# Layer-normed 32-head attention plus routed low-rank experts, one output projection

A Trainium2 kernel in raw Bass, and a series of changes to it. Each change is traced through the code, then its result is given.

`project_inputs` normalises `x`, splits it and the weights into float32r high and low parts, and stores queries, keys, values and expert activations to DRAM scratch. `attend` walks 32 heads of 16 key tiles: for later heads `scores` finds the row maxima, the negated maxima are loaded into row `PACK` of `qp[s]` against ones in row `PACK` of `kp[s]`, and `scores_t` then feeds the exponentials. Keys and queries rotate through three slots; the slot of head 0 is `qk0`, which lies over the freed `ehi`. `project_output` multiplies the stored context and expert rows by `w2` and adds the bias and `x`. Each engine runs its own program, and explicit semaphores order them all.

## The inputs

The reference program's inputs, by name, type and shape:

~~~text
L0_attn_x: float32 [1, 2048, 1024]
L0_attn_attn_qkvw: float32 [1024, 3072]
L0_attn_attn_qkvb: float32 [3072]
L0_attn_attn_ow: float32 [1024, 1024]
L0_attn_attn_ob: float32 [1024]
L0_ffn_A_w: float32 [512, 1024]
L0_ffn_B_w: float32 [1024, 512]
L0_ffn_Wq_w: float32 [16, 1024]
L0_ffn_keys: float32 [64, 16]
~~~

## The kernel

This version passes the check below. Parts that the changes do not touch are left out, as marked.

~~~python
from contextlib import ExitStack
import concourse.bass as bass
from concourse import mybir
F32 = mybir.dt.float32
F32R = mybir.dt.float32r
ALU = mybir.AluOpType
ACT = mybir.ActivationFunctionType
AX_X = mybir.AxisListType.X
P = 128
T = 2048
D = 1024
HEADS = 32
HD = D // HEADS
SCALE = HD ** -0.5
EPS = 1e-5
KT = D // P
TT = T // P
NQ = 512
QB = T // NQ
CHUNK = NQ // P
EXPERTS = 64
RANK = 8
BOTTLENECK = EXPERTS * RANK
ROUTER = 16
SCALING = 2.0
LOWEST = -3.0e38
ROUTER_BLOCK = 0
QK_BLOCKS = 2 * D // P
Z_BLOCKS = BOTTLENECK // P
Z0 = 1 + QK_BLOCKS
BLOCKS = Z0 + Z_BLOCKS
WROW = KT * P + 1
WSLOT = (KT * P // HD + 1) * HD
V_TILES = 8
V_GROUPS = (D // NQ) * (TT // V_TILES)
V_STEPS = V_GROUPS * KT
V_SLOTS = 4
PACK = 3 * HD
BASE_TILE = 0
CHAIN_TILES = [3, 6, 9, 12, 14]
POOL_TILES = [1, 2, 4, 5, 7, 8, 10, 11, 13, 15]
POOL_ORDER = [2, 3, 4, 5, 6, 7, 8, 9, 10, 11, 12, 13, 15, 14]
LAST_CHAIN_TILES = [3, 6, 9]
LAST_POOL_TILES = [1, 2, 4, 5, 7, 8, 10]
LAST_POOL_ORDER = [2, 3, 4, 5, 6, 7, 8, 9, 10]
LAST_ONES_TILES = [11, 12, 13, 14, 15]
LAST = HEADS - 1
SLOTS = 3
RING = 8
LEAD = 4
TRANSPOSED_AT = TT - LEAD + 1
WIDE_FROM = (HEADS - 2, TT - LEAD)
SUMS_AT, RECIPROCAL_AT = 6, 9
OUT_KT = KT + Z_BLOCKS
READY_KT = OUT_KT - 1
FIRST_KT = 4
EARLY = 6
def wait(eng, sem, value):
    if isinstance(value, int) and value <= 0:
        return
    eng.wait_ge(sem, value)
def project_inputs(nc, x, wcat, wv, vb, keys_t, qk_scr, v_scr, gate_scr, cz_scr, ehi, qk0, part_max0):
    with ExitStack() as ctx:
        def sb(name, shape, dt=F32):
            return ctx.enter_context(nc.sbuf_tensor(name, shape, dt))
        def sem(name):
            return ctx.enter_context(nc.semaphore(name))
        xhi = sb("xhi", [P, KT, T], F32R)
        xlo = sb("xlo", [P, KT, T], F32R)
        wraw = sb("wraw", [P, 2, WSLOT])
        whi = sb("whi", [P, 2, KT * P], F32R)
        wlo = sb("wlo", [P, 2, KT * P], F32R)
        elo = sb("elo", [P, 2, T])
        stage = sb("stage", [P, 2 * T])
        ident = sb("ident", [P, P])
        keys = sb("keys", [ROUTER, EXPERTS])
        vbias = sb("vbias", [P, D])
        stats = sb("stats", [P, CHUNK, 2, 6])
        mv = sb("mv", [P, CHUNK, 2])
# ... lines 80 to 84 left out
        ps = ctx.enter_context(nc.psum_tensor("ps_a", [P, 8, NQ], F32))
# ... lines 86 to 138 left out
        def quarter(blk, nb):
            return 4 * blk + nb + 1
        def product(blk, nb):
            return 2 * nb + blk + 1 if isinstance(blk, int) and blk < 2 else quarter(blk, nb)
        def hi_count(blk, nb):
            return 4 * blk + nb - 3
        def v_slot(w, n):
            r = n % V_SLOTS
            return w[:, 1 - r // 2, r % 2 * NQ:(r % 2 + 1) * NQ]
# ... lines 148 to 153 left out
        QK_STORED = 32 * QK_BLOCKS // 2
        V_STORED = 16 * V_GROUPS
# ... lines 156 to 159 left out
        def pair(i):
            return [(u, 2 * i + u + 1) for u in range(2)]
        qp0, kp0 = (qk0[:, u, :] for u in range(2))
        def maxima0(q):
            return [divmod(n, QB) for n in range(5 * (q - 2), min(5 * (q - 1), QB * TT))] if q >= 2 else []
        def bank0(t, b):
            return 4 + (QB * t + b) % 4
        block = ctx.enter_context(nc.Block())
        @block.sync
        def _(sp):
            def load_w(blk, slot):
                sp.dma_start(wraw[:, slot, 0:WROW], wcat[bass.ds(blk, 1), :, :].rearrange("a p n -> (a p) n")) \
                    .then_inc(w_loaded[slot], 16)
            def load_gates(b, u):
                for r in range(RANK):
                    sp.dma_start(gates[r::RANK, u, :], gate_scr[16 * b:16 * b + 16, :]) \
                        .then_inc(gates_loaded[u], 16)
            def store_qk(blk, u):
                row = (blk - 1) * P
                for part, ev in ((0, ehi), (1, elo)):
                    sp.dma_start(qk_scr[part, bass.ds(row, P), :], ev[:, u, :]).then_inc(stored[u], 16)
            for t in range(CHUNK):
                sp.dma_start(x_in[:, t, :], x[t * P:(t + 1) * P, :]).then_inc(x_loaded[t], 16)
# ... lines 183 to 186 left out
            with sp.Fori(1, QB) as c:
                for t in range(CHUNK):
                    sp.wait_ge(xn_ready, CHUNK * c + t - CHUNK + 1)
                    sp.dma_start(x_in[:, t, :], x[bass.ds((CHUNK * c + t) * P, P), :]).then_inc(x_loaded[t], 16)
            sp.wait_ge(wlo_done, 1)
            load_w(2, 0)
            def after_qk(i):
# ... lines 194 to 206 left out
            def store_v(q):
# ... lines 208 to 210 left out
                sp.dma_start(v_scr[t * P:(t + CHUNK) * P, half * NQ:(half + 1) * NQ].rearrange("(j p) c -> p j c", p=P),
                             v_out[:, CHUNK * (q % 2):CHUNK * (q % 2 + 1), :]).then_inc(stored[q % 2], 16)
            for u, blk in pair(QK_BLOCKS // 2 - 1):
                sp.wait_ge(lo_done, quarter(blk, 3))
# ... lines 215 to 217 left out
            for n in range(V_SLOTS, V_STEPS):
                sp.wait_ge(vlo_done, n - V_SLOTS + 1)
                load_v(n)
                if n == V_SLOTS + 1:
# ... lines 222 to 224 left out
                if n == V_SLOTS + 3:
                    for u in range(2):
                        sp.wait_ge(stored[u], QK_STORED)
                    for row, dst in ((0, qp0), (D, kp0)):
                        for r, hl in enumerate((0, 0, 1) if row == 0 else (0, 1, 0)):
# ... lines 230 to 234 left out
            for u in range(2):
                sp.wait_ge(vlo_done, V_STEPS - 2 + 2 * u)
                load_w(Z0 + u, (u + 1) % 2)
            for q in range(2 * V_GROUPS - 4, 2 * V_GROUPS):
                store_v(q)
            for b in range(Z_BLOCKS):
                blk, u = Z0 + b, b % 2
                sp.wait_ge(lo_done, quarter(blk, 3))
                for half in range(2):
                    c = slice(half * T // 2, (half + 1) * T // 2)
                    sp.dma_start(cz_scr[b * P:(b + 1) * P, c], elo[:, u, c]).then_inc(stored[u], 16)
                if blk + 2 < BLOCKS:
                    load_w(blk + 2, (u + 1) % 2)
                    load_gates(b + 2, u)
            sp.wait_ge(neg0_ready, 1)
            sp.dma_start(qp0[PACK:PACK + 1, :].bitcast(F32), neg_max0[:, :]).then_inc(negmax0_loaded, 16)
            sp.wait_ge(negmax0_loaded, 16)
            for u in range(2):
                sp.wait_ge(stored[u], QK_STORED + V_STORED + 32 * Z_BLOCKS // 2)
        @block.gpsimd
        def _(pool):
            pool.memset(ident[:, :], 0.0).then_inc(ident_done, 1)
            pool.wait_ge(ident_done, 1)
            pool.affine_select(out=ident[:, :], in_=ident[:, :], compare_op=ALU.not_equal, fill=1.0,
                               base=0, pattern=[[-1, P]], channel_multiplier=1).then_inc(ident_done, 1)
            def split(blk, slot):
                pool.wait_ge(whi_done, blk + 1)
                pool.tensor_tensor(wlo[:, slot, :], wraw[:, slot, 0:KT * P], whi[:, slot, :].bitcast(F32),
                                   ALU.subtract).then_inc(wlo_done, 1)
            split(0, 0)
            with pool.Fori(0, QK_BLOCKS // 2) as i:
                for u, blk in pair(i):
                    split(blk, (u + 1) % 2)
            for n in range(V_STEPS):
                pool.wait_ge(vhi_done, n + 1)
                pool.tensor_tensor(v_slot(wlo, n), v_slot(wraw, n), v_slot(whi, n).bitcast(F32), ALU.subtract) \
                    .then_inc(vlo_done, 1)
            for blk in range(Z0, BLOCKS):
                split(blk, blk % 2)
            pool.wait_ge(wlo_done, BLOCKS)
            pool.wait_ge(stored[1], QK_STORED)
            pool.memset(kp0[PACK:PACK + 1, :].bitcast(F32), 1.0).then_inc(ones0_done, 1)
            pool.wait_ge(ones0_done, 1)
        @block.tensor
        def _(pe):
            pe.wait_ge(ident_done, 2)
            def transpose_x(c, half):
                for t in (2 * half, 2 * half + 1):
                    n = CHUNK * c + t
                    pe.wait_ge(xn_ready, n + 1)
                    wait(pe, xlo_done, n - 1)
                    for k in range(KT):
                        last = pe.transpose(ps[:, 4 + 2 * (t % 2) + k // 4, (k % 4) * P:(k % 4 + 1) * P],
                                            xn[:, t, k * P:(k + 1) * P], ident[:, :])
                    last.then_inc(xt_ready, 1)
            def project(slot, nb):
                n = 0
                tk = bass.ds(nb * NQ, NQ)
# ... lines 293 to 299 left out
            def qk_block(u, blk):
                pe.wait_ge(wlo_done, blk + 1)
                for nb in range(QB):
                    wait(pe, lo_done, quarter(blk - 1, nb))
                    project((u + 1) % 2, nb)
            def first_block(blk, c):
                pe.wait_ge(wlo_done, blk + 1)
                if blk == 0:
                    pe.wait_ge(xhi_done, CHUNK * (c + 1))
# ... lines 309 to 335 left out
            for n in range(V_STEPS):
                g, k = divmod(n, KT)
                pe.wait_ge(vlo_done, n + 1)
                for j in range(V_TILES):
                    if k == 0 and g >= 1:
# ... lines 341 to 344 left out
                    for i, (xx, w) in enumerate(((xhi, whi), (xlo, whi), (xhi, wlo))):
                        last = pe.matmul(ps[:, j, :], xx[:, k, t * P:(t + 1) * P], v_slot(w, n),
                                         start=(k == 0 and i == 0), stop=(k == KT - 1 and i == 2))
                    if k == KT - 1:
                        last.then_inc(v_ready, 1)
                if k < KT - 1:
                    last.then_inc(v_ready, 1)
            def maximum0(t, b):
                n = QB * t + b
                if n == 0:
                    pe.wait_ge(kq0_loaded, 16 * 6)
                    pe.wait_ge(v_taken, V_TILES * V_GROUPS)
                wait(pe, max0_free, n - 3)
                pe.matmul(ps[:, bank0(t, b), :], qp0[0:PACK, t * P:(t + 1) * P], kp0[0:PACK, b * NQ:(b + 1) * NQ],
                          start=True, stop=True).then_inc(max0_ready, 1)
            for z in range(Z_BLOCKS):
                blk = Z0 + z
                pe.wait_ge(wlo_done, blk + 1)
                for nb in range(QB):
                    if z == 0:
                        pe.wait_ge(v_taken, V_TILES * (V_GROUPS - 1) + nb + 1)
                    else:
                        pe.wait_ge(lo_done, quarter(blk - 1, nb))
                    left0 = maxima0(QB * z + nb)
# ... lines 369 to 382 left out
        def _(act):
            def round_w(blk, slot, loads):
                act.wait_ge(w_loaded[slot], 16 * loads)
                wait(act, mm_ready, product(blk - 2, 3) if not isinstance(blk, int) or blk >= 2 else 0)
                act.activation(whi[:, slot, :], wraw[:, slot, 0:KT * P], ACT.Copy).then_inc(whi_done, 1)
            def deviation(c, half):
                for t in (2 * half, 2 * half + 1):
# ... lines 390 to 407 left out
            def q_part(u, blk, nb):
                c = slice(nb * NQ, (nb + 1) * NQ)
                act.wait_ge(mm_ready, product(blk, nb))
                act.activation(ehi[:, u, c].bitcast(F32R), ps[:, nb, :], ACT.Identity,
                               bias=wraw[:, (u + 1) % 2, KT * P:WROW]).then_inc(hi_done, 1)
            def round_v(n):
                act.wait_ge(vw_loaded[n % V_SLOTS], 16 * (n // V_SLOTS + 1))
                if n < V_SLOTS:
                    act.wait_ge(mm_ready, product(Z0 - 2 + n // 2, 3))
                else:
                    act.wait_ge(v_ready, v_step(n - V_SLOTS))
                act.activation(v_slot(whi, n), v_slot(wraw, n), ACT.Copy).then_inc(vhi_done, 1)
            for u, blk in pair(0):
                for nb in range(QB):
# ... lines 422 to 427 left out
            with act.Fori(1, QK_BLOCKS // 2 - 1) as i:
                for u, blk in pair(i):
                    act.wait_ge(stored[u], 32 * i)
                    for nb in range(QB):
                        if nb == 1:
                            round_w(blk + 1, u, i + 2)
                        q_part(u, blk, nb)
            for u, blk in pair(QK_BLOCKS // 2 - 1):
                act.wait_ge(stored[u], 32 * (QK_BLOCKS // 2 - 1))
                for nb in range(QB):
                    if nb == 1 and u == 0:
# ... lines 439 to 450 left out
        def _(dve):
# ... lines 452 to 540 left out
            with dve.Fori(1, QK_BLOCKS // 2) as i:
                for u, blk in pair(i):
                    dve.wait_ge(stored[u], 32 * i)
                    rest(u, blk)
            dve.wait_ge(vbias_loaded, 16)
            for n in range(V_GROUPS * V_TILES):
                g, j = divmod(n, V_TILES)
                half = v_place(g)[0]
                dve.wait_ge(v_ready, v_tile(g, j))
                dve.wait_ge(stored[j // CHUNK], QK_STORED + 16 * g)
                dve.tensor_tensor(v_out[:, j, :], ps[:, j, :], vbias[:, half * NQ:(half + 1) * NQ], ALU.add) \
                    .then_inc(v_taken, 1)
            for b in range(Z_BLOCKS):
                blk, u = Z0 + b, b % 2
                dve.wait_ge(stored[u], QK_STORED + V_STORED + 32 * (b // 2))
                dve.wait_ge(gates_loaded[u], 16 * RANK * (b // 2 + 1))
                for nb in range(QB):
# ... lines 558 to 570 left out
def attend(nc, qk_scr, v_scr, recip_scr, cz_scr, w2, w_early, early_loaded, qk0, part_max0, craw, ready_loaded, tail):
    with ExitStack() as ctx:
        def sb(name, shape, dt=F32):
            return ctx.enter_context(nc.sbuf_tensor(name, shape, dt))
        def sem(name):
            return ctx.enter_context(nc.semaphore(name))
# ... lines 577 to 586 left out
        row_max = [sb(f"row_max{s}", [P, TT]) for s in range(2)]
        neg_max = [sb(f"neg_max{s}", [TT, P]) for s in range(2)]
        ones = sb("ones", [P, HD])
        ident = sb("ident_b", [P, P])
        ps = ctx.enter_context(nc.psum_tensor("ps_b", [P, 8, NQ], F32))
        ST_BANKS, RING_BANKS = 3, 4
        RING_BANK, PV_BANK = 3, 7
        ident_done = sem("b_ident_done")
        ones_done = sem("ones_done")
        kq_loaded = [sem(f"kq_loaded{s}") for s in range(SLOTS)]
        v_loaded = [sem(f"v_loaded{s}") for s in range(SLOTS)]
        negmax_loaded = [sem(f"negmax_loaded{s}") for s in range(SLOTS)]
        st_ready = sem("st_ready")
        exp_done = sem("exp_done")
        pv_done = sem("pv_done")
        pool_done = sem("pool_done")
        cleared = sem("cleared")
        chained = [sem("chained0"), sem("chained1")]
        mx_ready = sem("mx_ready")
        mx_free = sem("mx_free")
        rowmax_ready = sem("rowmax_ready")
# ... lines 608 to 610 left out
        sums_taken = sem("sums_taken")
        sums_spread = sem("sums_spread")
        recip_done = sem("recip_done")
        recip_stored = sem("recip_stored")
        recip_loaded = sem("recip_loaded")
        ctx_ready = sem("ctx_ready")
        ctx_stored = [sem("ctx_stored0"), sem("ctx_stored1")]
        def loads(h):
            return h // SLOTS + (1 if h % SLOTS else 0)
        def maxima_at(h, t):
            if h == 0:
                first, count = (6 * (t - 1), 6) if t < 6 else (30 + 5 * (t - 6), 5)
                return [(1 + n // 64, n // QB % TT, n % QB) for n in range(first, first + count)] if t else []
            hn, tn = (h + 1, t + LEAD) if t + LEAD < TT else (h + 2, t + LEAD - TT)
            return [(hn, tn, b) for b in range(QB)] if hn < HEADS else []
        ring_order = []
        for h in range(HEADS):
            for t in range(TT):
                ring_order += [("max", *u) for u in maxima_at(h, t)]
# ... lines 630 to 636 left out
        for u in ring_order:
            maxima_until.append(maxima_until[-1] + (u[0] == "max"))
            ready_until.append(ready_until[-1] + (u[0] != "sum"))
        def ring_bank(u):
            if u == ("sum", LAST, 0, 0):
                u = ("sum", LAST - 1, 0, 0)
            return RING_BANK + ring_place[u] % RING_BANKS
# ... lines 644 to 646 left out
        wide = [(first_wide + i) % ST_BANKS for i in range(ST_BANKS)] + unused
        def st_bank(n):
            if n < first_wide:
                return n % ST_BANKS
            return wide[(n - first_wide) % len(wide)]
# ... lines 652 to 657 left out
        def wait_ring(eng, u):
            if u == ("sum", LAST, 0, 0):
                eng.wait_ge(sums_taken, LAST)
                return
            n = ring_place[u] - RING_BANKS
            if n < 0:
                return
            kind, h = ring_order[n][:2]
            if kind == "max":
                eng.wait_ge(mx_free, maxima_until[n + 1])
            elif kind == "sum":
                eng.wait_ge(sums_taken, h + 1)
            else:
                eng.wait_ge(neg_ready, h)
        def pool_tiles(h):
            return LAST_POOL_TILES if h == LAST else POOL_TILES
# ... lines 674 to 681 left out
        def based(h, t):
            return t == BASE_TILE
        def slot(h, t):
            return ((TT - 1) * h + t - 1) % RING
        def tile(h, t):
# ... lines 687 to 696 left out
        def _(sp):
            def load_keys(h):
                s, row = h % SLOTS, h * HD + D
                for r, hl in enumerate((0, 1, 0)):
                    sp.dma_start(kp[s][r * HD:(r + 1) * HD, :].bitcast(F32), qk_scr[hl, row:row + HD, :]) \
                        .then_inc(kq_loaded[s], 16)
            def load_queries(h):
                s, row = h % SLOTS, h * HD
                for r, hl in enumerate((0, 0, 1)):
                    sp.dma_start(qp[s][r * HD:(r + 1) * HD, :].bitcast(F32), qk_scr[hl, row:row + HD, :]) \
                        .then_inc(kq_loaded[s], 16)
            def load_values(h):
                s = h % SLOTS
                sp.dma_start(vh[s][:, :, :], v_scr[:, h * HD:(h + 1) * HD].rearrange("(t p) c -> p t c", p=P)) \
                    .then_inc(v_loaded[s], 16)
            def load_negmax(h):
                s = h % SLOTS
                sp.wait_ge(neg_ready, h)
                sp.dma_start(qp[s][PACK:PACK + 1, :].bitcast(F32), neg_max[h % 2][:, :]).then_inc(negmax_loaded[s], 16)
            def invert_sums(h):
                sp.wait_ge(sums_taken, h + 1)
                for b in range(QB):
                    sp.dma_start(sums_q[b * HD:(b + 1) * HD, :], sums_b[b * HD:b * HD + 1, :]) \
                        .then_inc(sums_spread, 16)
                sp.wait_ge(recip_done, h + 1)
                sp.dma_start(recip_scr.rearrange("(p c) -> p c", p=P), recip_q[:, :]).then_inc(recip_stored, 16)
                sp.wait_ge(recip_stored, 16 * (h + 1))
                for b in range(QB):
                    sp.dma_start(recip_b[b * HD:(b + 1) * HD, :],
                                 recip_scr[b * NQ:(b + 1) * NQ].partition_broadcast(HD)).then_inc(recip_loaded, 16)
            def store_ctx(h):
                for b in range(QB):
                    sp.wait_ge(ctx_ready, h + 1)
                    sp.dma_start(cz_scr[BOTTLENECK + h * HD:BOTTLENECK + (h + 1) * HD, b * NQ:(b + 1) * NQ],
                                 out_ctx[h % 2][b * HD:(b + 1) * HD, :]).then_inc(ctx_stored[h % 2], 16)
            def load_ready_rows():
                for s in range(2):
# ... lines 734 to 747 left out
            for h in range(HEADS):
                if h >= 1:
                    sp.wait_ge(pv_done, TT * h)
                    if h + 2 < HEADS:
                        load_keys(h + 2)
                    if h >= 2:
                        store_ctx(h - 2)
                    if h == LAST:
                        load_ready_rows()
                    if h + 2 < HEADS:
                        sp.wait_ge(pv_done, TT * h + 4)
                        load_queries(h + 2)
                    invert_sums(h - 1)
                    if h + 2 < HEADS:
                        load_values(h + 2)
                if h < LAST:
                    load_negmax(h + 1)
            store_ctx(LAST - 1)
            for s in range(2):
                sp.wait_ge(ctx_stored[s], 16 * QB * (HEADS // 2 - (LAST % 2 == s)))
            sp.wait_ge(sums_taken, HEADS)
            for b in range(QB):
                sp.dma_start(sums_q[b * HD:(b + 1) * HD, :], sums_b[b * HD:b * HD + 1, :]).then_inc(last_spread, 16)
        @block.gpsimd
        def _(pool):
            pool.memset(ident[:, :], 0.0).then_inc(ident_done, 1)
            pool.wait_ge(ident_done, 1)
            pool.affine_select(out=ident[:, :], in_=ident[:, :], compare_op=ALU.not_equal, fill=1.0,
                               base=0, pattern=[[-1, P]], channel_multiplier=1).then_inc(ident_done, 1)
            pool.memset(ones[:, :], 1.0).then_inc(ones_done, 1)
            for s in range(1, SLOTS):
                pool.wait_ge(ones_done, s)
                pool.memset(kp[s][PACK:PACK + 1, :].bitcast(F32), 1.0).then_inc(ones_done, 1)
            pool.wait_ge(ones_done, SLOTS)
            def add(h, t):
                n = pool_tiles(h).index(t)
                acc = psum_p[h % 2]
                if n == 1:
                    wait(pool, sum_ready, h - 1)
                else:
                    pool.wait_ge(pool_done, pool_adds(h) + n - 1)
                pool.wait_ge(exp_done, 64 * h + 4 * t + 4)
                first = acc if n > 1 else tile(h, pool_tiles(h)[0])
                pool.tensor_tensor(acc[:, :], first[:, :], tile(h, t)[:, :], ALU.add).then_inc(pool_done, 1)
            def normalise(h):
                pool.wait_ge(raw_done, h + 1)
                pool.wait_ge(recip_loaded, 16 * QB * (h + 1))
                wait(pool, ctx_stored[h % 2], 16 * QB * (h // 2))
                pool.tensor_tensor(out_ctx[h % 2][:, :], raw_ctx[h % 3][:, :], recip_b[:, :], ALU.mult) \
                    .then_inc(ctx_ready, 1)
            def chain(h, t):
                if t == chain_tiles(h)[0]:
                    pool.wait_ge(pv_done, TT * h + BASE_TILE + 1)
                wait(pool, chained[h % 2], chain_count(h, t) - 16)
                pool.wait_ge(exp_done, 64 * h + 4 * t + 4)
                pool.sem_inc(cleared, 1)
                pool.dma_start(psum_q[h % 2][:, :], tile(h, t)[:, :], accum_op=ALU.add) \
                    .then_inc(chained[h % 2], 16)
            for h in range(HEADS):
                if h >= 2:
                    normalise(h - 2)
                for t in LAST_POOL_ORDER if h == LAST else POOL_ORDER:
                    if h == LAST and t == LAST_POOL_TILES[-1]:
                        normalise(LAST - 1)
                    if t in chain_tiles(h):
                        chain(h, t)
                    else:
                        add(h, t)
        @block.tensor
        def _(pe):
            def scores_t(h, t, b):
                n = 64 * h + 4 * t + b
                s = h % SLOTS
                if before_in_bank[n] is not None:
                    pe.wait_ge(exp_done, before_in_bank[n] + 1)
                elif n >= ST_BANKS:
                    pe.wait_ge(mx_free, all_maxima)
                pe.matmul(ps[:, st_bank(n), :], kp[s][0:PACK + 1, t * P:(t + 1) * P],
                          qp[s][0:PACK + 1, b * NQ:(b + 1) * NQ], start=True, stop=True).then_inc(st_ready, 1)
            def scores(hn, tn, b):
                s = hn % SLOTS
                u = ("max", hn, tn, b)
                wait_ring(pe, u)
                if tn == 0 and b == 0:
                    pe.wait_ge(kq_loaded[s], 16 * 6 * loads(hn))
                pe.matmul(ps[:, ring_bank(u), :], qp[s][0:PACK, tn * P:(tn + 1) * P],
                          kp[s][0:PACK, b * NQ:(b + 1) * NQ], start=True, stop=True).then_inc(mx_ready, 1)
            def transpose_max(h):
                u = ("flip", h, 0, 0)
                if h == 1:
                    pe.wait_ge(ident_done, 2)
                pe.wait_ge(rowmax_ready, h)
                wait_ring(pe, u)
                pe.transpose(ps[0:TT, ring_bank(u), 0:P], row_max[h % 2][:, :], ident[:, :]).then_inc(mx_ready, 1)
            def values(h, t):
                pe.wait_ge(exp_done, 64 * h + 4 * t + 4)
                if t == 0:
                    pe.wait_ge(v_loaded[h % SLOTS], 16 * (h // SLOTS + 1))
                    wait(pe, raw_done, h)
                for b in range(QB):
# ... lines 848 to 855 left out
            def sums(h):
# ... lines 857 to 860 left out
                pe.wait_ge(pool_done, pool_count(h, POOL_TILES[-1]))
                sum_of(ring_bank(u), psum_p[h % 2], False, True).then_inc(sum_ready, 1)
            def last_sums(t):
                u = ("sum", LAST, 0, 0)
# ... lines 865 to 887 left out
            for h in range(HEADS):
                if h >= 1:
                    pe.wait_ge(ones_done, SLOTS)
                    pe.wait_ge(negmax_loaded[h % SLOTS], 16 * loads(h))
                for t in range(TT):
                    step(h, t)
# ... lines 894 to 902 left out
            pe.wait_ge(pool_done, pool_count(LAST, LAST_POOL_TILES[-1]))
            sum_of(bank, psum_p[LAST % 2], False, True).then_inc(sum_ready, 1)
        @block.scalar
        def _(act):
            def take_raw(h):
                act.wait_ge(pv_done, TT * (h + 1))
                wait(act, ctx_ready, h - 2)
                act.activation(raw_ctx[h % 3][:, :], ps[:, PV_BANK, :], ACT.Copy).then_inc(raw_done, 1)
            def take_sums(h):
                act.wait_ge(sum_ready, h + 1)
                wait(act, sums_spread, 16 * QB * h)
                act.activation(sums_b[:, :], ps[:, ring_bank(("sum", h, 0, 0)), :], ACT.Copy).then_inc(sums_taken, 1)
            def wait_tile(h, t):
                if based(h, t):
                    wait(act, sum_ready, h - 1)
                    return
                if previous[h, t] is None:
                    return
                hp, tp = previous[h, t]
                act.wait_ge(pv_done, TT * hp + tp + 1)
                if tp in chain_tiles(hp):
                    act.wait_ge(chained[hp % 2], chain_count(hp, tp))
                elif tp in pool_tiles(hp):
                    act.wait_ge(pool_done, pool_count(hp, tp))
            for h in range(HEADS):
                for t in range(TT):
                    wait_tile(h, t)
                    for b in range(QB):
                        n = 64 * h + 4 * t + b
                        act.wait_ge(st_ready, n + 1)
                        act.activation(tile(h, t)[:, b * NQ:(b + 1) * NQ], ps[:, st_bank(n), :],
                                       ACT.Exp, scale=SCALE).then_inc(exp_done, 1)
                    if t == 0 and h >= 1:
                        take_raw(h - 1)
                    if t == SUMS_AT and h >= 1:
                        take_sums(h - 1)
            take_raw(LAST)
            take_sums(LAST)
        @block.vector
        def _(dve):
            def take_max(hn, tn, b):
                u = ("max", hn, tn, b)
                dve.wait_ge(mx_ready, ready_count(u))
                dve.tensor_reduce(part_max[hn % 2][:, tn, b:b + 1], ps[:, ring_bank(u), :], AX_X, ALU.max) \
                    .then_inc(mx_free, 1)
            def take_transposed(h):
                u = ("flip", h, 0, 0)
                if h >= 3:
                    dve.wait_ge(negmax_loaded[(h - 2) % SLOTS], 16 * loads(h - 2))
                dve.wait_ge(mx_ready, ready_count(u))
                dve.tensor_scalar(neg_max[h % 2][:, :].bitcast(F32R), ps[0:TT, ring_bank(u), 0:P], -1.0, None,
                                  ALU.mult).then_inc(neg_ready, 1)
            def reciprocal(h):
                dve.wait_ge(sums_spread, 16 * QB * (h + 1))
                wait(dve, recip_stored, 16 * h)
                dve.reciprocal(recip_q[:, :], sums_q[:, :]).then_inc(recip_done, 1)
            def row_maxima(h):
                dve.wait_ge(mx_free, 64 * h)
                dve.tensor_reduce(row_max[h % 2][:, :], part_max[h % 2][:, :, :], AX_X, ALU.max) \
                    .then_inc(rowmax_ready, 1)
            for h in range(HEADS):
                for t in range(TT):
                    for u in maxima_at(h, t):
                        take_max(*u)
                    if t == RECIPROCAL_AT and h >= 1:
                        reciprocal(h - 1)
                    if (h + 1, TT - 1, QB - 1) in maxima_at(h, t):
                        row_maxima(h + 1)
                    if t == TRANSPOSED_AT and h < LAST:
                        take_transposed(h + 1)
def project_output(nc, x, w2, bias, cz_scr, w_early, early_loaded, ehi, recip_scr, craw, ready_loaded, tail, out):
    with ExitStack() as ctx:
        def sb(name, shape, dt=F32):
            return ctx.enter_context(nc.sbuf_tensor(name, shape, dt))
        def sem(name):
            return ctx.enter_context(nc.semaphore(name))
# ... lines 979 to 986 left out
        ps = ctx.enter_context(nc.psum_tensor("ps_c", [P, 8, NQ], F32))
# ... lines 988 to 1004 left out
        PIECES = {0: [(0, FIRST_KT), (FIRST_KT, READY_KT), (READY_KT, OUT_KT)], 1: [(0, READY_KT), (READY_KT, OUT_KT)]}
# ... lines 1006 to 1015 left out
        def _(sp):
            def load(i, u):
                tok = bass.ds((2 * i + u) * P, P)
                sp.dma_start(craw[:, u, :, :], cz_scr[:, tok].rearrange("(k p) t -> p k t", p=P)) \
                    .then_inc(c_loaded[u], 16)
                sp.dma_start(xt[:, u, :], x[tok, :]).then_inc(x_loaded[u], 16)
            def load_w(k):
                sp.dma_start(w_late[:, k - EARLY, :], w2[k * P:(k + 1) * P, :]).then_inc(w_loaded[k - EARLY], 16)
            for k in range(EARLY, EARLY + 3):
                load_w(k)
            sp.wait_ge(last_recip, 1)
            sp.dma_start(recip_scr.rearrange("(p c) -> p c", p=P), recip_q[:, :]).then_inc(last_recip_stored, 16)
            load_w(EARLY + 3)
            sp.wait_ge(last_recip_stored, 16)
            for b in range(QB):
                sp.dma_start(recip_b[b * HD:(b + 1) * HD, :],
                             recip_scr[b * NQ:(b + 1) * NQ].partition_broadcast(HD)).then_inc(last_recip_loaded, 16)
            for k in range(EARLY + 4, OUT_KT):
                load_w(k)
            sp.wait_ge(last_ready, 1)
            for b in range(QB):
                sp.dma_start(cz_scr[BOTTLENECK + LAST * HD:BOTTLENECK + HEADS * HD, b * NQ:(b + 1) * NQ],
                             sums_b[b * HD:(b + 1) * HD, :]).then_inc(last_stored, 16)
            sp.wait_ge(last_stored, 16 * QB)
            for u in range(2):
                sp.dma_start(craw[:, u, READY_KT, :], cz_scr[READY_KT * P:OUT_KT * P, u * P:(u + 1) * P]) \
                    .then_inc(c_loaded[u], 16)
            sp.dma_start(ob[:, :], bias.partition_broadcast(P)).then_inc(ob_loaded, 16)
            for u in range(2):
                sp.dma_start(xt[:, u, :], x[u * P:(u + 1) * P, :]).then_inc(x_loaded[u], 16)
            with sp.Fori(0, TT // 2 - 1) as i:
                for u in range(2):
                    n = 2 * i + u + 1
                    sp.wait_ge(clo_done, n)
                    sp.wait_ge(res_ready, n)
                    load(i + 1, u)
                    sp.dma_start(out[bass.ds((2 * i + u) * P, P), :], res[:, u, :]).then_inc(out_stored[u], 16)
            for u in range(2):
                n = TT - 1 + u
                sp.wait_ge(res_ready, n)
                sp.dma_start(out[(n - 1) * P:n * P, :], res[:, u, :]).then_inc(out_stored[u], 16)
            for u in range(2):
                sp.wait_ge(out_stored[u], 16 * TT // 2)
        @block.gpsimd
        def _(pool):
            pool.wait_ge(last_recip_loaded, 16 * QB)
            pool.tensor_tensor(sums_b[:, :], raw_last[:, :], recip_b[:, :], ALU.mult).then_inc(last_ready, 1)
            pool.wait_ge(last_ready, 1)
            pool.wait_ge(ob_loaded, 16)
            with pool.Fori(0, TT // 2) as i:
                for u in range(2):
                    pool.wait_ge(x_loaded[u], 16 * (i + 1))
                    pool.tensor_tensor(xt[:, u, :], xt[:, u, :], ob[:, :], ALU.add).then_inc(xb_done, 1)
        @block.tensor
        def _(pe):
            def tile(i, u, first=False):
                if not first:
                    pe.wait_ge(chi_done, 2 * i + u + 1)
                    pe.wait_ge(clo_done, 2 * i + u + 1)
                wait(pe, res_ready, 2 * i + u - 1)
                n = 0
                for k in range(OUT_KT):
                    if first:
                        for n_piece, (k0, k1) in enumerate(PIECES[u]):
                            if k == k0:
                                pe.wait_ge(*piece_done(u, n_piece, chi_part, chi_done))
                                pe.wait_ge(*piece_done(u, n_piece, clo_part, clo_done))
                    if first and u == 0:
                        pe.wait_ge(whi_done, k + 1)
                        pe.wait_ge(wlo_done, k + 1)
                    for c, w in ((chi, whi), (chi, wlo), (clo, whi)):
                        for b in range(2):
                            last = pe.matmul(ps[:, 2 * u + b, :], c[:, u, k, :], w[:, k, b * NQ:(b + 1) * NQ],
                                             start=(n == 0), stop=(n == 3 * OUT_KT - 1))
                        n += 1
                last.then_inc(mm_ready, 1)
            tile(0, 0, True)
            tile(0, 1, True)
            with pe.Fori(1, TT // 2) as i:
                for u in range(2):
                    tile(i, u)
        @block.scalar
        def _(act):
            def split(i, u):
                act.wait_ge(c_loaded[u], 16 * (i + 1))
                wait(act, mm_ready, 2 * i + u - 1)
                act.activation(chi[:, u, :, :], craw[:, u, :, :], ACT.Copy).then_inc(chi_done, 1)
            def split_piece(u, piece):
                k0, k1 = PIECES[u][piece]
                act.wait_ge(ready_loaded[u] if k1 <= READY_KT else c_loaded[u], 16)
                act.activation(chi[:, u, k0:k1, :], craw[:, u, k0:k1, :], ACT.Copy) \
                    .then_inc(piece_done(u, piece, chi_part, chi_done)[0], 1)
            def split_w(k):
                act.wait_ge(early_loaded if k < EARLY else w_loaded[k - EARLY], 16)
                act.activation(whi[:, k, :], raw_w(k), ACT.Copy).then_inc(whi_done, 1)
            split_piece(0, 0)
            split_w(0)
            split_w(1)
            split_piece(0, 1)
            for k in range(2, OUT_KT):
                split_w(k)
            split_piece(1, 0)
            split_piece(0, 2)
            split_piece(1, 1)
            with act.Fori(1, TT // 2) as i:
                for u in range(2):
                    split(i, u)
        @block.vector
        def _(dve):
            def split(i, u):
                dve.wait_ge(chi_done, 2 * i + u + 1)
                dve.tensor_tensor(clo[:, u, :, :], craw[:, u, :, :], chi[:, u, :, :].bitcast(F32), ALU.subtract) \
                    .then_inc(clo_done, 1)
            def split_piece(u, piece):
                k0, k1 = PIECES[u][piece]
                dve.wait_ge(*piece_done(u, piece, chi_part, chi_done))
                dve.tensor_tensor(clo[:, u, k0:k1, :], craw[:, u, k0:k1, :], chi[:, u, k0:k1, :].bitcast(F32),
                                  ALU.subtract).then_inc(piece_done(u, piece, clo_part, clo_done)[0], 1)
            def split_w(k):
                dve.wait_ge(whi_done, k + 1)
                dve.tensor_tensor(wlo[:, k, :], raw_w(k), whi[:, k, :].bitcast(F32), ALU.subtract) \
                    .then_inc(wlo_done, 1)
            def finish(i, u):
                dve.wait_ge(mm_ready, 2 * i + u + 1)
                dve.wait_ge(xb_done, 2 * i + u + 1)
                wait(dve, out_stored[u], 16 * i)
                dve.tensor_tensor(res[:, u, :], ps[:, 2 * u:2 * u + 2, :].rearrange("p b n -> p (b n)"),
                                  xt[:, u, :], ALU.add).then_inc(res_ready, 1)
            split_piece(0, 0)
            split_w(0)
            dve.wait_ge(last_spread, 16 * QB)
            dve.reciprocal(recip_q[:, :], sums_q[:, :]).then_inc(last_recip, 1)
            split_w(1)
            split_piece(0, 1)
            for k in range(2, OUT_KT):
                split_w(k)
            split_piece(1, 0)
            split_piece(0, 2)
            split_piece(1, 1)
            for u in range(2):
                finish(0, u)
                split(1, u)
            with dve.Fori(1, TT // 2 - 1) as i:
                for u in range(2):
                    finish(i, u)
                    split(i + 1, u)
            for u in range(2):
                finish(TT // 2 - 1, u)
def build(nc, x, wcat, wv, vb, keys_t, w2, bias, out):
    qk_scr = nc.dram_tensor("qk_scr", [2, 2 * D, T], F32, kind="Internal").ap()
    v_scr = nc.dram_tensor("v_scr", [T, D], F32, kind="Internal").ap()
    gate_scr = nc.dram_tensor("gate_scr", [EXPERTS, T], F32, kind="Internal").ap()
    recip_scr = nc.dram_tensor("recip_scr", [T], F32, kind="Internal").ap()
    cz_scr = nc.dram_tensor("cz_scr", [D + BOTTLENECK, T], F32, kind="Internal").ap()
    with ExitStack() as ctx:
        with nc.sbuf_tensor("ehi", [P, 2, T], F32) as ehi:
            pass
        qk0 = ctx.enter_context(nc.sbuf_tensor("qk0", [P, 2, T], F32R))
        part_max0 = ctx.enter_context(nc.sbuf_tensor("part_max0", [P, TT, QB], F32))
        project_inputs(nc, x, wcat, wv, vb, keys_t, qk_scr, v_scr, gate_scr, cz_scr, ehi, qk0, part_max0)
        w_early = ctx.enter_context(nc.sbuf_tensor("w2_early", [P, EARLY, D], F32))
        early_loaded = ctx.enter_context(nc.semaphore("early_loaded"))
        craw = ctx.enter_context(nc.sbuf_tensor("craw", [P, 2, OUT_KT, P], F32))
        ready_loaded = [ctx.enter_context(nc.semaphore(f"ready_loaded{u}")) for u in range(2)]
        tail = [ctx.enter_context(nc.sbuf_tensor(n, [P, w], F32))
                for n, w in (("raw_last", NQ), ("sums_b", NQ), ("recip_b", NQ), ("sums_q", T // P), ("recip_q", T // P))]
        tail.append(ctx.enter_context(nc.semaphore("last_spread")))
        attend(nc, qk_scr, v_scr, recip_scr, cz_scr, w2, w_early, early_loaded, qk0, part_max0, craw, ready_loaded, tail)
        project_output(nc, x, w2, bias, cz_scr, w_early, early_loaded, ehi, recip_scr, craw, ready_loaded, tail, out)
def kernel(**inputs):
# ... lines 1186 to 1207 left out
    aps = [nc.dram_tensor(n, a.shape, F32, kind="ExternalInput").ap() for n, a in arrays.items()]
    out = nc.dram_tensor("out", [T, D], F32, kind="ExternalOutput").ap()
# ... lines 1210 to 1213 left out
~~~

## The check

Each version is built for the chip and then run in the instruction-level simulator with its race detector on. The run must end, and the outputs must be finite and agree with the reference within bounds. A version can fail by a data race (a PSUM bank conflict among them), a semaphore race, a deadlock, NaN or inf, wrong values, a read of memory that it has not written, or a refusal by the build. The simulator fills memory that was never written with NaN and refuses most reads of bytes that still belong to an earlier tile.

## Change 1, to the kernel above

~~~diff
--- before.py
+++ after.py
@@ -269,12 +269,16 @@
                 pool.wait_ge(vhi_done, n + 1)
                 pool.tensor_tensor(v_slot(wlo, n), v_slot(wraw, n), v_slot(whi, n).bitcast(F32), ALU.subtract) \
                     .then_inc(vlo_done, 1)
+                if n == KT:
+                    for u in range(2):
+                        pool.wait_ge(stored[u], QK_STORED)
+                    pool.wait_ge(vlo_done, n + 1)
+                    pool.memset(qk0[PACK:P, :, :].bitcast(F32), 0.0).then_inc(ones0_done, 1)
+                    pool.wait_ge(ones0_done, 1)
+                    pool.memset(kp0[PACK:PACK + 1, :].bitcast(F32), 1.0).then_inc(ones0_done, 1)
+                    pool.wait_ge(ones0_done, 2)
             for blk in range(Z0, BLOCKS):
                 split(blk, blk % 2)
-            pool.wait_ge(wlo_done, BLOCKS)
-            pool.wait_ge(stored[1], QK_STORED)
-            pool.memset(kp0[PACK:PACK + 1, :].bitcast(F32), 1.0).then_inc(ones0_done, 1)
-            pool.wait_ge(ones0_done, 1)
         @block.tensor
         def _(pe):
             pe.wait_ge(ident_done, 2)
@@ -353,9 +357,10 @@
                 n = QB * t + b
                 if n == 0:
                     pe.wait_ge(kq0_loaded, 16 * 6)
+                    pe.wait_ge(ones0_done, 2)
                     pe.wait_ge(v_taken, V_TILES * V_GROUPS)
                 wait(pe, max0_free, n - 3)
-                pe.matmul(ps[:, bank0(t, b), :], qp0[0:PACK, t * P:(t + 1) * P], kp0[0:PACK, b * NQ:(b + 1) * NQ],
+                pe.matmul(ps[:, bank0(t, b), :], qp0[:, t * P:(t + 1) * P], kp0[:, b * NQ:(b + 1) * NQ],
                           start=True, stop=True).then_inc(max0_ready, 1)
             for z in range(Z_BLOCKS):
                 blk = Z0 + z
@@ -593,6 +598,8 @@
         RING_BANK, PV_BANK = 3, 7
         ident_done = sem("b_ident_done")
         ones_done = sem("ones_done")
+        zero_done = sem("zero_done")
+        row_cleared = sem("row_cleared")
         kq_loaded = [sem(f"kq_loaded{s}") for s in range(SLOTS)]
         v_loaded = [sem(f"v_loaded{s}") for s in range(SLOTS)]
         negmax_loaded = [sem(f"negmax_loaded{s}") for s in range(SLOTS)]
@@ -617,6 +624,8 @@
         ctx_stored = [sem("ctx_stored0"), sem("ctx_stored1")]
         def loads(h):
             return h // SLOTS + (1 if h % SLOTS else 0)
+        def kq_count(h):
+            return 16 * (7 * loads(h) - (1 if h % SLOTS else 0))
         def maxima_at(h, t):
             if h == 0:
                 first, count = (6 * (t - 1), 6) if t < 6 else (30 + 5 * (t - 6), 5)
@@ -705,6 +714,10 @@
                 for r, hl in enumerate((0, 0, 1)):
                     sp.dma_start(qp[s][r * HD:(r + 1) * HD, :].bitcast(F32), qk_scr[hl, row:row + HD, :]) \
                         .then_inc(kq_loaded[s], 16)
+            def clear_row(h):
+                s = h % SLOTS
+                sp.dma_start(qp[s][PACK:PACK + 1, :].bitcast(F32), kp[s][PACK + 1:PACK + 2, :].bitcast(F32)) \
+                    .then_inc(kq_loaded[s], 16)
             def load_values(h):
                 s = h % SLOTS
                 sp.dma_start(vh[s][:, :, :], v_scr[:, h * HD:(h + 1) * HD].rearrange("(t p) c -> p t c", p=P)) \
@@ -757,6 +770,7 @@
                     if h + 2 < HEADS:
                         sp.wait_ge(pv_done, TT * h + 4)
                         load_queries(h + 2)
+                        clear_row(h + 2)
                     invert_sums(h - 1)
                     if h + 2 < HEADS:
                         load_values(h + 2)
@@ -774,10 +788,12 @@
             pool.wait_ge(ident_done, 1)
             pool.affine_select(out=ident[:, :], in_=ident[:, :], compare_op=ALU.not_equal, fill=1.0,
                                base=0, pattern=[[-1, P]], channel_multiplier=1).then_inc(ident_done, 1)
+            for s in range(1, SLOTS):
+                pool.memset(kp[s][PACK:P, :].bitcast(F32), 0.0).then_inc(zero_done, 1)
+            for s in range(1, SLOTS):
+                pool.wait_ge(zero_done, SLOTS - 1)
+                pool.memset(kp[s][PACK:PACK + 1, :].bitcast(F32), 1.0).then_inc(ones_done, 1)
             pool.memset(ones[:, :], 1.0).then_inc(ones_done, 1)
-            for s in range(1, SLOTS):
-                pool.wait_ge(ones_done, s)
-                pool.memset(kp[s][PACK:PACK + 1, :].bitcast(F32), 1.0).then_inc(ones_done, 1)
             pool.wait_ge(ones_done, SLOTS)
             def add(h, t):
                 n = pool_tiles(h).index(t)
@@ -822,16 +838,19 @@
                     pe.wait_ge(exp_done, before_in_bank[n] + 1)
                 elif n >= ST_BANKS:
                     pe.wait_ge(mx_free, all_maxima)
-                pe.matmul(ps[:, st_bank(n), :], kp[s][0:PACK + 1, t * P:(t + 1) * P],
-                          qp[s][0:PACK + 1, b * NQ:(b + 1) * NQ], start=True, stop=True).then_inc(st_ready, 1)
+                pe.matmul(ps[:, st_bank(n), :], kp[s][:, t * P:(t + 1) * P],
+                          qp[s][:, b * NQ:(b + 1) * NQ], start=True, stop=True).then_inc(st_ready, 1)
             def scores(hn, tn, b):
                 s = hn % SLOTS
                 u = ("max", hn, tn, b)
                 wait_ring(pe, u)
                 if tn == 0 and b == 0:
-                    pe.wait_ge(kq_loaded[s], 16 * 6 * loads(hn))
-                pe.matmul(ps[:, ring_bank(u), :], qp[s][0:PACK, tn * P:(tn + 1) * P],
-                          kp[s][0:PACK, b * NQ:(b + 1) * NQ], start=True, stop=True).then_inc(mx_ready, 1)
+                    pe.wait_ge(kq_loaded[s], kq_count(hn))
+                    if hn == 1:
+                        pe.wait_ge(ones_done, SLOTS)
+                        pe.wait_ge(row_cleared, SLOTS - 1)
+                pe.matmul(ps[:, ring_bank(u), :], qp[s][:, tn * P:(tn + 1) * P],
+                          kp[s][:, b * NQ:(b + 1) * NQ], start=True, stop=True).then_inc(mx_ready, 1)
             def transpose_max(h):
                 u = ("flip", h, 0, 0)
                 if h == 1:
@@ -960,6 +979,8 @@
                 dve.wait_ge(mx_free, 64 * h)
                 dve.tensor_reduce(row_max[h % 2][:, :], part_max[h % 2][:, :, :], AX_X, ALU.max) \
                     .then_inc(rowmax_ready, 1)
+            for s in range(1, SLOTS):
+                dve.memset(qp[s][PACK:P, :].bitcast(F32), 0.0).then_inc(row_cleared, 1)
             for h in range(HEADS):
                 for t in range(TT):
                     for u in maxima_at(h, t):
~~~

The change widens the score and maximum matmuls from `PACK` or `PACK + 1` rows to all 128, zeroing the extra rows by memsets and row `PACK` of `qp[s]` by `clear_row`. Two things are to be checked: whether the `qk0[PACK:P]` memset falls after the last `ehi` store and before `maximum0` reads, and whether `kq_count` equals the `kq_loaded` increments issued before each head's `scores`.

`build` frees `ehi` before it allocates `qk0` at the same size, so the two share bytes. `store_qk` adds 32 to `stored[u]` per block, 8 blocks per `u`: the 256 of `QK_STORED`. Pool awaits it for both `u` before the memset, and `maximum0` awaits `ones0_done` of 2, so that place holds. `clear_row(h + 2)` starts at head 3, so heads 1 and 2 add 96, head 3 adds 112, and slot 1 reaches 208 at head 4. `kq_count` gives those numbers.

Pool's opening lines in `attend` decide. `pool.affine_select` writes `ident` on partitions 0-127, with core 6 on 96-111. The next instruction, the zero memset of `kp[s][PACK:P, :]`, starts at partition 96, and its cores count from there, so core 0 takes 96-111. No wait for `ident_done` of 2 stands between.

The Trainium skill, "GPSIMD Engine Reference", says a core starts its next instruction once its own share is finished. Two cores can thus write the same sixteen partitions at once, a race although the buffers differ. `pool.memset(ones[:, :], 1.0)`, issued with no wait on the row `PACK` memsets before it, repeats the fault later in the queue.

Verdict: it fails with a data race.

Result: the version failed with a data race.

~~~text
RaceCondition: Serialization hazard (Pool instruction with Q7 core 6 writing SBUF partitions 96-111 then Pool instruction with Q7 core 0 writing SBUF partitions 96-111): the earlier instruction is Pool instruction #64 and engine Pool is only synchronized with Pool instructions through #63 when the current instruction issues; two Q7 cores both reading, or both writing, the same 16 SBUF partitions at the same time can corrupt data and hang the Pool engine (seen on trn2 hardware). Make the Pool engine wait for the earlier instruction's completion before it issues the current one.
Earlier instruction:
[cut]
~~~

## Change 2, to the kernel above

~~~diff
--- before.py
+++ after.py
@@ -30,7 +30,6 @@
 Z0 = 1 + QK_BLOCKS
 BLOCKS = Z0 + Z_BLOCKS
 WROW = KT * P + 1
-WSLOT = (KT * P // HD + 1) * HD
 V_TILES = 8
 V_GROUPS = (D // NQ) * (TT // V_TILES)
 V_STEPS = V_GROUPS * KT
@@ -67,7 +66,7 @@
             return ctx.enter_context(nc.semaphore(name))
         xhi = sb("xhi", [P, KT, T], F32R)
         xlo = sb("xlo", [P, KT, T], F32R)
-        wraw = sb("wraw", [P, 2, WSLOT])
+        wraw = sb("wraw", [P, 2, WROW])
         whi = sb("whi", [P, 2, KT * P], F32R)
         wlo = sb("wlo", [P, 2, KT * P], F32R)
         elo = sb("elo", [P, 2, T])
@@ -168,7 +167,7 @@
         @block.sync
         def _(sp):
             def load_w(blk, slot):
-                sp.dma_start(wraw[:, slot, 0:WROW], wcat[bass.ds(blk, 1), :, :].rearrange("a p n -> (a p) n")) \
+                sp.dma_start(wraw[:, slot, :], wcat[bass.ds(blk, 1), :, :].rearrange("a p n -> (a p) n")) \
                     .then_inc(w_loaded[slot], 16)
             def load_gates(b, u):
                 for r in range(RANK):
@@ -705,6 +704,10 @@
                 for r, hl in enumerate((0, 0, 1)):
                     sp.dma_start(qp[s][r * HD:(r + 1) * HD, :].bitcast(F32), qk_scr[hl, row:row + HD, :]) \
                         .then_inc(kq_loaded[s], 16)
+            def clear_row(h):
+                s = h % SLOTS
+                sp.dma_start(qp[s][PACK:PACK + 1, :].bitcast(F32), kp[s][PACK + 1:PACK + 2, :].bitcast(F32)) \
+                    .then_inc(kq_loaded[s], 16)
             def load_values(h):
                 s = h % SLOTS
                 sp.dma_start(vh[s][:, :, :], v_scr[:, h * HD:(h + 1) * HD].rearrange("(t p) c -> p t c", p=P)) \
~~~

The change narrows each `wraw` slot from `WSLOT` to `WROW` columns, deletes `WSLOT`, and defines `clear_row` without calling it. Two things are to be checked: whether every view of `wraw` stays inside `WROW` columns and the tensors allocated after it still start at legal addresses, and whether the increments on `kq_loaded` still match the `16 * 6 * loads(hn)` that `scores` awaits.

`WROW` is 1024 + 1 = 1025 columns; `WSLOT` was 1056. `load_w` fills all 1025, as its old slice `0:WROW` did. `split` and `round_w` use `0:KT * P`, columns 0-1023. The bias in `q_part` is `KT * P:WROW`, column 1024. `v_slot` takes two runs of 512, ending at column 1024 exclusive. Every one of these views ends inside the narrower slot.

Slot 1 now begins 4100 bytes into `wraw`, and the tensor takes 8200 bytes per partition. Both are multiples of 4, and the Trainium skill, "SBUF — State Buffer", asks only that an operand start at a multiple of its element size. `whi` and the tensors behind it stay legal, with 248 bytes less in use.

`load_keys` and `load_queries` issue three DMAs of 16 each, 96 per head on `kq_loaded[s]`. `scores` awaits 96 for head 1, 192 for head 4 in the same slot, and 96 for head 3, the first load of slot 0. `clear_row` is only defined, so it issues no DMA and adds nothing. Row `PACK` needs no clearing either, since `scores` reads `0:PACK`.

Verdict: it passes the check.

Result: the version passed the check.

## Change 3, to the kernel above

~~~diff
--- before.py
+++ after.py
@@ -269,12 +269,16 @@
                 pool.wait_ge(vhi_done, n + 1)
                 pool.tensor_tensor(v_slot(wlo, n), v_slot(wraw, n), v_slot(whi, n).bitcast(F32), ALU.subtract) \
                     .then_inc(vlo_done, 1)
+                if n == KT:
+                    for u in range(2):
+                        pool.wait_ge(stored[u], QK_STORED)
+                    pool.wait_ge(vlo_done, n + 1)
+                    pool.memset(qk0[PACK:P, :, :].bitcast(F32), 0.0).then_inc(ones0_done, 1)
+                    pool.wait_ge(ones0_done, 1)
+                    pool.memset(kp0[PACK:PACK + 1, :].bitcast(F32), 1.0).then_inc(ones0_done, 1)
+                    pool.wait_ge(ones0_done, 2)
             for blk in range(Z0, BLOCKS):
                 split(blk, blk % 2)
-            pool.wait_ge(wlo_done, BLOCKS)
-            pool.wait_ge(stored[1], QK_STORED)
-            pool.memset(kp0[PACK:PACK + 1, :].bitcast(F32), 1.0).then_inc(ones0_done, 1)
-            pool.wait_ge(ones0_done, 1)
         @block.tensor
         def _(pe):
             pe.wait_ge(ident_done, 2)
@@ -593,6 +597,7 @@
         RING_BANK, PV_BANK = 3, 7
         ident_done = sem("b_ident_done")
         ones_done = sem("ones_done")
+        zero_done = sem("zero_done")
         kq_loaded = [sem(f"kq_loaded{s}") for s in range(SLOTS)]
         v_loaded = [sem(f"v_loaded{s}") for s in range(SLOTS)]
         negmax_loaded = [sem(f"negmax_loaded{s}") for s in range(SLOTS)]
@@ -617,6 +622,8 @@
         ctx_stored = [sem("ctx_stored0"), sem("ctx_stored1")]
         def loads(h):
             return h // SLOTS + (1 if h % SLOTS else 0)
+        def kq_count(h):
+            return 16 * (7 * loads(h) - (1 if h % SLOTS else 0))
         def maxima_at(h, t):
             if h == 0:
                 first, count = (6 * (t - 1), 6) if t < 6 else (30 + 5 * (t - 6), 5)
@@ -705,6 +712,10 @@
                 for r, hl in enumerate((0, 0, 1)):
                     sp.dma_start(qp[s][r * HD:(r + 1) * HD, :].bitcast(F32), qk_scr[hl, row:row + HD, :]) \
                         .then_inc(kq_loaded[s], 16)
+            def clear_row(h):
+                s = h % SLOTS
+                sp.dma_start(qp[s][PACK:PACK + 1, :].bitcast(F32), kp[s][PACK + 1:PACK + 2, :].bitcast(F32)) \
+                    .then_inc(kq_loaded[s], 16)
             def load_values(h):
                 s = h % SLOTS
                 sp.dma_start(vh[s][:, :, :], v_scr[:, h * HD:(h + 1) * HD].rearrange("(t p) c -> p t c", p=P)) \
@@ -757,6 +768,7 @@
                     if h + 2 < HEADS:
                         sp.wait_ge(pv_done, TT * h + 4)
                         load_queries(h + 2)
+                        clear_row(h + 2)
                     invert_sums(h - 1)
                     if h + 2 < HEADS:
                         load_values(h + 2)
@@ -777,6 +789,7 @@
             pool.memset(ones[:, :], 1.0).then_inc(ones_done, 1)
             for s in range(1, SLOTS):
                 pool.wait_ge(ones_done, s)
+                pool.wait_ge(zero_done, 2 * s)
                 pool.memset(kp[s][PACK:PACK + 1, :].bitcast(F32), 1.0).then_inc(ones_done, 1)
             pool.wait_ge(ones_done, SLOTS)
             def add(h, t):
@@ -822,16 +835,18 @@
                     pe.wait_ge(exp_done, before_in_bank[n] + 1)
                 elif n >= ST_BANKS:
                     pe.wait_ge(mx_free, all_maxima)
-                pe.matmul(ps[:, st_bank(n), :], kp[s][0:PACK + 1, t * P:(t + 1) * P],
-                          qp[s][0:PACK + 1, b * NQ:(b + 1) * NQ], start=True, stop=True).then_inc(st_ready, 1)
+                pe.matmul(ps[:, st_bank(n), :], kp[s][:, t * P:(t + 1) * P],
+                          qp[s][:, b * NQ:(b + 1) * NQ], start=True, stop=True).then_inc(st_ready, 1)
             def scores(hn, tn, b):
                 s = hn % SLOTS
                 u = ("max", hn, tn, b)
                 wait_ring(pe, u)
                 if tn == 0 and b == 0:
-                    pe.wait_ge(kq_loaded[s], 16 * 6 * loads(hn))
-                pe.matmul(ps[:, ring_bank(u), :], qp[s][0:PACK, tn * P:(tn + 1) * P],
-                          kp[s][0:PACK, b * NQ:(b + 1) * NQ], start=True, stop=True).then_inc(mx_ready, 1)
+                    pe.wait_ge(kq_loaded[s], kq_count(hn))
+                    if hn == 1:
+                        pe.wait_ge(ones_done, SLOTS)
+                pe.matmul(ps[:, ring_bank(u), :], qp[s][:, tn * P:(tn + 1) * P],
+                          kp[s][:, b * NQ:(b + 1) * NQ], start=True, stop=True).then_inc(mx_ready, 1)
             def transpose_max(h):
                 u = ("flip", h, 0, 0)
                 if h == 1:
@@ -960,6 +975,9 @@
                 dve.wait_ge(mx_free, 64 * h)
                 dve.tensor_reduce(row_max[h % 2][:, :], part_max[h % 2][:, :, :], AX_X, ALU.max) \
                     .then_inc(rowmax_ready, 1)
+            for s in range(1, SLOTS):
+                for rows in (kp[s], qp[s]):
+                    dve.memset(rows[PACK:P, :].bitcast(F32), 0.0).then_inc(zero_done, 1)
             for h in range(HEADS):
                 for t in range(TT):
                     for u in maxima_at(h, t):
~~~

The change widens the matmuls in `scores_t` and `scores` to 128 rows, zeroing the extra rows by memsets and `clear_row`, and leaves `maximum0` at `PACK` rows. Two things are to be checked: whether row `PACK` of `qp[s]` is zero whenever `scores` reads it, with `kq_count` matching the increments, and whether the `qk0[PACK:P]` memset is ordered against the `ehi` stores and the `neg_max0` load.

Vector zeroes rows 96-127 of `kp[1]`, `qp[1]`, `kp[2]` and `qp[2]`, raising `zero_done` to 4. Pool awaits 2, then 4, before it writes 1.0 to row 96 of each `kp[s]`. `scores` awaits `ones_done` of 3 at head 1, so heads 1 and 2 find zeros. From head 3 on, `clear_row` copies row 97 of `kp[s]` over the old negated maximum; that row stays zero because `load_keys` writes rows 0-95. The copy is a seventh increment of 16: `kq_count` gives 96 for heads 1 and 2, 112 for head 3, and 208 for head 4, which is 96 + 112. `load_negmax` refills the row only after `neg_ready`, behind `mx_free` of 64 per head.

The `qk0` memset waits until both `stored[u]` reach 256: 8 blocks of two stores of 16, so every `ehi` store has landed. Pool awaits its own `vlo_done` before it and `ones0_done` of 2 after it, ahead of the subtraction of V step 9. SP awaits `vlo_done` of 32 before the `neg_max0` load, so the zeros come first. `maximum0` reads only rows 0-95, which the memset leaves alone.

Verdict: it passes the check.

Result: the version passed the check.

## Change 4, on top of change 3

~~~diff
--- before.py
+++ after.py
@@ -30,7 +30,6 @@
 Z0 = 1 + QK_BLOCKS
 BLOCKS = Z0 + Z_BLOCKS
 WROW = KT * P + 1
-WSLOT = (KT * P // HD + 1) * HD
 V_TILES = 8
 V_GROUPS = (D // NQ) * (TT // V_TILES)
 V_STEPS = V_GROUPS * KT
@@ -67,7 +66,7 @@
             return ctx.enter_context(nc.semaphore(name))
         xhi = sb("xhi", [P, KT, T], F32R)
         xlo = sb("xlo", [P, KT, T], F32R)
-        wraw = sb("wraw", [P, 2, WSLOT])
+        wraw = sb("wraw", [P, 2, WROW])
         whi = sb("whi", [P, 2, KT * P], F32R)
         wlo = sb("wlo", [P, 2, KT * P], F32R)
         elo = sb("elo", [P, 2, T])
@@ -168,7 +167,7 @@
         @block.sync
         def _(sp):
             def load_w(blk, slot):
-                sp.dma_start(wraw[:, slot, 0:WROW], wcat[bass.ds(blk, 1), :, :].rearrange("a p n -> (a p) n")) \
+                sp.dma_start(wraw[:, slot, :], wcat[bass.ds(blk, 1), :, :].rearrange("a p n -> (a p) n")) \
                     .then_inc(w_loaded[slot], 16)
             def load_gates(b, u):
                 for r in range(RANK):
@@ -269,16 +268,12 @@
                 pool.wait_ge(vhi_done, n + 1)
                 pool.tensor_tensor(v_slot(wlo, n), v_slot(wraw, n), v_slot(whi, n).bitcast(F32), ALU.subtract) \
                     .then_inc(vlo_done, 1)
-                if n == KT:
-                    for u in range(2):
-                        pool.wait_ge(stored[u], QK_STORED)
-                    pool.wait_ge(vlo_done, n + 1)
-                    pool.memset(qk0[PACK:P, :, :].bitcast(F32), 0.0).then_inc(ones0_done, 1)
-                    pool.wait_ge(ones0_done, 1)
-                    pool.memset(kp0[PACK:PACK + 1, :].bitcast(F32), 1.0).then_inc(ones0_done, 1)
-                    pool.wait_ge(ones0_done, 2)
             for blk in range(Z0, BLOCKS):
                 split(blk, blk % 2)
+            pool.wait_ge(wlo_done, BLOCKS)
+            pool.wait_ge(stored[1], QK_STORED)
+            pool.memset(kp0[PACK:PACK + 1, :].bitcast(F32), 1.0).then_inc(ones0_done, 1)
+            pool.wait_ge(ones0_done, 1)
         @block.tensor
         def _(pe):
             pe.wait_ge(ident_done, 2)
@@ -768,7 +763,6 @@
                     if h + 2 < HEADS:
                         sp.wait_ge(pv_done, TT * h + 4)
                         load_queries(h + 2)
-                        clear_row(h + 2)
                     invert_sums(h - 1)
                     if h + 2 < HEADS:
                         load_values(h + 2)
~~~

The change narrows `wraw` to `WROW`, replaces the early `qk0` and `kp0` memsets with one late memset of `kp0` row `PACK`, and drops the `clear_row` call. Two things are to be checked: whether the remaining `kq_loaded` increments reach `kq_count(hn)` for every head, and whether all 128 rows of `qp[0]` and `kp[0]` hold defined, correct values when `scores_t` and `scores` read them.

`load_keys` and `load_queries` issue three DMAs of 16 each, so a head adds 96 to `kq_loaded[s]`; the seventh 16 went with the `clear_row` call. `kq_count` is 96 for heads 1 and 2, but 112 for head 3, the first load of slot 0. The next load of that slot, head 6, waits for `pv_done` of 64, which needs head 3 finished. `scores(3, 0, 0)` would therefore park forever. `maxima_at` schedules it only at head 1, `t` = 12, however.

Head 0 comes earlier. `qk0` lies over the freed `ehi`. Its six loads serve rows 0-95, the late memset writes row 96 of `kp0`, and the `neg_max0` load writes row 96 of `qp0`. The deleted `pool.memset(qk0[PACK:P, :, :].bitcast(F32), 0.0)` was what gave `qk0` its rows 97-127.

`maximum0` stops at `PACK`, but `scores_t` takes `kp[s][:, t * P:(t + 1) * P]` and `qp[s][:, b * NQ:(b + 1) * NQ]`, all 128 rows. Its first matmul for head 0 reads bytes of `qk0` that still belong to `ehi`, which the check refuses. On a chip, the leftover projections would enter the scores of head 0.

Verdict: it reads memory that it has not written, or goes out of bounds.

Result: the version read memory that it had not written, or went out of bounds.

~~~text
RuntimeError: Attempt to read data for sbuf tensor qk0 (id: 7) accessed memory that's potentially conflicting with
  - ehi (line 1183, 
~~~
